# A change to a kernel

A Trainium2 kernel in raw Bass. Each change is traced through the code before it is run; then its result is given, and at the end why.

## The inputs

From the reference program:

~~~python
kernel_name = 'mk_macaron_d1_jaxref_r8_90f061'
~~~

The reference program's inputs, by name, type and shape:

~~~text
L0_attn_x: float32 [8, 1024, 128]
L0_attn_W_in: float32 [128, 772]
L0_attn_conv_w: float32 [512, 4]
L0_attn_conv_b: float32 [512]
L0_attn_dt_bias: float32 [4]
L0_attn_A_log: float32 [4]
L0_attn_D: float32 [4]
L0_attn_norm_w: float32 [256]
L0_attn_W_out: float32 [256, 128]
L0_ffn_router_w: float32 [8, 128]
L0_ffn_w_gate: float32 [8, 128, 256]
L0_ffn_w_up: float32 [8, 128, 256]
L0_ffn_w_down: float32 [8, 256, 128]
~~~

## The kernel

This version passes the check below. Parts that the changes do not touch are left out, as marked.

~~~python
import concourse.bass as bass
from concourse import mybir
from contextlib import ExitStack
P = 128
D = 128
BATCH, SEQ = 8, 1024
N = BATCH * SEQ
TILES = N // P
E = 8
H = 256
XB = 4
T = 512
HALF = TILES // 2
SLOTS = N // T + E - 1
REGION = N // 2 + T
WROW = 2 * H + 2 * D
LN_EPS = 1e-5
INNER = 2 * D
HEADS, HD = 4, 64
STATE = 128
CONV = INNER + 2 * STATE
CH = CONV // P
CONV_K = 4
ZW = INNER + HEADS
CT = SEQ // P
FLOOR = -110.0
# ... lines 27 to 29 left out
i32 = mybir.dt.int32
ALU = mybir.AluOpType
ACT = mybir.ActivationFunctionType
AX = mybir.AxisListType
ds = bass.ds
class Chain:
    def __init__(self, eng, sem, base=0):
        self.eng, self.sem, self.base, self.n = eng, sem, base, 0
    def __call__(self, ins):
        ins.then_inc(self.sem, 1)
        self.n += 1
        self.eng.wait_ge(self.sem, self.base + self.n)
def bc(ap, shape):
    return ap.broadcast_to(shape)
def build(nc, io, out):
    ctx = ExitStack()
    with ctx:
        def sb(name, shape, dt=fp32):
            return ctx.enter_context(nc.sbuf_tensor(name, shape, dt))
        def sem(name):
            return ctx.enter_context(nc.semaphore(name))
        banks = [ctx.enter_context(nc.psum_tensor(f"bank{i}", [P, 512], fp32)) for i in range(8)]
# ... lines 52 to 57 left out
        after = sb("after", [P, P])
        ones = sb("ones", [P, P])
# ... lines 60 to 64 left out
        zeros = sb("zeros", [P, T // P * D])
        slot_no = sb("slot_no", [P, SLOTS])
        rw_sb = sb("rw_sb", [D, E])
# ... lines 68 to 74 left out
        w_dram = nc.dram_tensor("w_split", (E * P, 2 * WROW), fp32, kind="Internal").ap()
        xd_dram = [nc.dram_tensor(f"x_dispatched{h}", (E * REGION, D), fp32, kind="Internal").ap() for h in range(2)]
        yd_dram = [nc.dram_tensor(f"y_dispatched{h}", (SLOTS * T, D), fp32, kind="Internal").ap() for h in range(2)]
        class MixerWeights:
            STEPS = CONV_K + 2
            def __init__(self, tb):
                self.w_in = tb("w_in", [D, ZW + CONV])
                self.cw = tb("conv_w_rows", [D, CONV_K, CONV])
                self.scaled = tb("w_scaled", [D, CONV])
                self.norm_w = tb("norm_w", [P, 2])
                self.s_in = sem("mixer_weights_in")
                self.s_a = sem("mixer_a_exp")
                self.s_al = sem("mixer_a_clamped")
                self.s_chain = sem("mixer_weights_chain")
            def load(self, sp):
                for to, of in ((self.w_in[:], io["W_in"]), (self.cw[:], io["conv_wT"].partition_broadcast(P)),
                               (conv_b[:], io["conv_bT"]), (w_out[:], io["W_out"].rearrange("(c p) d -> p c d", p=P)),
                               (self.norm_w[:], io["norm_wT"]), (dt_bias[:], io["dt_bias"].partition_broadcast(P)),
                               (neg_a[:], io["A_log"].partition_broadcast(P)), (d_skip[:], io["D"].partition_broadcast(P))):
                    sp.dma_start(to, of).then_inc(self.s_in, 16)
            def start(self, dve):
                self.c = Chain(dve, self.s_chain)
                dve.wait_ge(self.s_in, 16 * 8)
            def split(self, high, low, of):
                self.c(nc.vector.tensor_copy(high, of))
                self.c(nc.vector.tensor_tensor(low, of, high.bitcast(fp32), ALU.subtract))
            def dve(self, dve, step):
                c = self.c
                if step < CONV_K:
                    c(nc.vector.tensor_tensor(self.scaled[:], self.w_in[:, INNER:INNER + CONV], self.cw[:, step, :], ALU.mult))
                    self.split(wc[0][:, step, :], wc[1][:, step, :], self.scaled[:])
                elif step == CONV_K:
                    for to, of in ((slice(0, INNER), slice(0, INNER)), (slice(INNER, ZW), slice(INNER + CONV, ZW + CONV))):
                        self.split(wz[0][:, to], wz[1][:, to], self.w_in[:, of])
                else:
                    for k in range(2):
                        c(nc.vector.tensor_scalar(w_out[:, k, :], w_out[:, k, :], self.norm_w[:, k:k + 1], None, ALU.mult))
                    nc.vector.tensor_scalar(neg_a[:], neg_a[:], 88.0, None, ALU.min).then_inc(self.s_al, 1)
            def act_end(self, act):
                act.wait_ge(self.s_al, 1)
                nc.scalar.activation(neg_a[:], neg_a[:], ACT.Exp).then_inc(self.s_a, 1)
            def dve_end(self, dve):
                dve.wait_ge(self.s_a, 1)
                self.c(nc.vector.tensor_scalar(neg_a[:], neg_a[:], -1.0, None, ALU.mult))
        class Setup:
            def __init__(self, tb):
                self.w_raw = tb("w_raw", [P, 2, WROW])
                self.w_two = [tb(f"w_two{i}", [P, 2 * WROW], f32r) for i in range(2)]
                self.s_x = [sem(f"x_loaded{b}") for b in range(BATCH // 2)]
                self.s_rw = sem("router_loaded")
                self.s_const = sem("constants_made")
                self.s_raw = [sem("raw_loaded0"), sem("raw_loaded1")]
                self.s_high = sem("weights_high")
                self.s_split = sem("weights_split")
                self.s_wst = [sem("weights_stored0"), sem("weights_stored1")]
            def sp(self, sp):
                for b in range(BATCH):
                    sp.dma_start(x_sb[:, CT * b:CT * b + CT, :],
                                 io["x"][b * SEQ:(b + 1) * SEQ, :].rearrange("(t p) d -> p t d", p=P)).then_inc(self.s_x[b // 2], 16)
                    if b == 0:
                        sp.dma_start(rw_sb[:], io["router_wT"]).then_inc(self.s_rw, 16)
                mixer_weights.load(sp)
                for e in range(E):
# ... lines 138 to 144 left out
            def act(self, act, q):
                act.wait_ge(self.s_split, q + 1)
                act.dma_start(w_dram[q * P:(q + 1) * P, :], self.w_two[q % 2][:].bitcast(fp32)).then_inc(self.s_wst[q % 2], 16)
            def act_end(self, act):
                for i in range(2):
                    act.wait_ge(self.s_wst[i], 16 * E // 2)
            def dve(self, dve, e):
                dve.wait_ge(self.s_raw[e % 2], 48 * (e // 2 + 1))
                if e >= 2:
                    dve.wait_ge(self.s_wst[e % 2], 16 * (e // 2))
                w = self.w_two[e % 2]
                nc.vector.tensor_copy(w[:, 0:WROW], self.w_raw[:, e % 2, :]).then_inc(self.s_high, 1)
                dve.wait_ge(self.s_high, e + 1)
                nc.vector.tensor_tensor(w[:, WROW:], self.w_raw[:, e % 2, :], w[:, 0:WROW].bitcast(fp32),
                                        ALU.subtract).then_inc(self.s_split, 1)
            def pool(self, pool):
                c = Chain(pool, sem("constants_chain"))
                nc.gpsimd.memset(ones[:], 1.0)
                nc.gpsimd.memset(ones_bf[:], 1.0)
                nc.gpsimd.memset(ident[:], 0.0)
                nc.gpsimd.memset(earlier8[:], 1.0)
                nc.gpsimd.memset(zeros[:], 0.0)
                c(nc.gpsimd.memset(region_step[:], float(REGION)))
                up = dict(pattern=[[1, P]], base=0, channel_multiplier=-1, fill=0.0)
                down = dict(pattern=[[-1, P]], base=0, channel_multiplier=1)
                nc.gpsimd.affine_select(out=ident[:], in_=ident[:], compare_op=ALU.not_equal, fill=1.0, **down)
                nc.gpsimd.affine_select(out=before_bf[:], in_=ones_bf[:], compare_op=ALU.is_gt, **up)
                nc.gpsimd.affine_select(out=upto[:], in_=ones[:], compare_op=ALU.is_ge, **up)
                nc.gpsimd.affine_select(out=after[:], in_=ones[:], compare_op=ALU.is_gt, fill=0.0, **down)
                nc.gpsimd.affine_select(out=earlier8[:], in_=earlier8[:], compare_op=ALU.is_gt,
                                        pattern=[[1, E], [-1, E]], base=0, channel_multiplier=0, fill=0.0)
                nc.gpsimd.memset(region_step[:, 0:1], 0.0)
                for to, pattern, base in ((rank8, [[-1, E]], E), (thresh, [[T, N // 2 // T]], 0), (slot_no, [[1, SLOTS]], 0),
                                          (region, [[REGION, E]], 0)):
                    last = nc.gpsimd.iota(to[:], pattern=pattern, base=base, channel_multiplier=0,
                                          allow_small_or_imprecise_dtypes=True)
                c(last)
                pool.sem_inc(self.s_const, 1)
        gate = sb("gate", [P, 2, TILES])
        slot_at = sb("slot_at", [P, 2, 2, SLOTS], i32)
        row = [sb("row1", [P, TILES], i32), sb("row2", [P, TILES], i32)]
        row_y = [sb("row_y1", [P, TILES], i32), sb("row_y2", [P, TILES], i32)]
        def rsqrt(c, r, v, tmp):
            c(nc.vector.tensor_scalar(r.bitcast(i32), v.bitcast(i32), -0.5, float(0x5F3759DF), ALU.mult, ALU.add))
            for _ in range(3):
                c(nc.vector.tensor_tensor(tmp, r, r, ALU.mult))
                c(nc.vector.scalar_tensor_tensor(out=tmp, in0=tmp, scalar=-0.5, in1=v, op0=ALU.mult, op1=ALU.mult))
                c(nc.vector.scalar_tensor_tensor(out=r, in0=tmp, scalar=1.5, in1=r, op0=ALU.add, op1=ALU.mult))
        def scatter(t, sent):
            for k in range(2):
                nc.gpsimd.indirect_dma_start(out=xd_dram[t // HALF], in_=xn_sb[:, t, :], in_offset=None,
                                             out_offset=bass.IndirectOffsetOnAxis(ap=row[k][:, t:t + 1], axis=0)
                                             ).then_inc(sent, 16)
        def gather(t, to, back):
            for k in range(2):
                nc.gpsimd.indirect_dma_start(out=to[k][:], out_offset=None, in_=yd_dram[t // HALF],
                                             in_offset=bass.IndirectOffsetOnAxis(ap=row_y[k][:, t:t + 1], axis=0)
                                             ).then_inc(back, 16)
        class Combine:
            s_back = [sem(f"rows_back{i}") for i in range(4)]
            s_one = sem("first_added")
            s_both = sem("both_added")
            def __init__(self, tb, layer):
                self.shift = TILES * layer
                self.y_in = [[tb(f"y_in{i}{k}", [P, D]) for k in range(2)] for i in range(4)]
            def wait_done(self, eng, tiles):
                eng.wait_ge(self.s_both, tiles + self.shift)
            def pool(self, pool, t):
                n = t + self.shift
                if n >= 4:
                    pool.wait_ge(self.s_both, n - 3)
                gather(t, self.y_in[n % 4], self.s_back[n % 4])
            def dve(self, dve, t):
                n = t + self.shift
                dve.wait_ge(self.s_back[n % 4], 32 * (n // 4 + 1))
                y = self.y_in[n % 4]
                nc.vector.scalar_tensor_tensor(out=x_sb[:, t, :], in0=y[0][:], scalar=gate[:, 0, t:t + 1],
                                               in1=x_sb[:, t, :], op0=ALU.mult, op1=ALU.add).then_inc(self.s_one, 1)
                dve.wait_ge(self.s_one, n + 1)
                nc.vector.scalar_tensor_tensor(out=x_sb[:, t, :], in0=y[1][:], scalar=gate[:, 1, t:t + 1],
                                               in1=x_sb[:, t, :], op0=ALU.mult, op1=ALU.add).then_inc(self.s_both, 1)
        def route(tag):
            with ExitStack() as tmp:
                tb = lambda name, shape, dt=fp32: tmp.enter_context(nc.sbuf_tensor(f"{tag}_{name}", shape, dt))
                route_in(tag, tb, Setup(tb) if tag == "r1" else None)
        def route_in(tag, tb, setup):
            G = 8
            Q = TILES // G
            QH = Q // 2
# ... lines 234 to 279 left out
            with nc.Block() as block:
                @block.vector
                def _(dve):
# ... lines 283 to 334 left out
                    def slots(h):
# ... lines 336 to 341 left out
                        c(nc.vector.tensor_tensor(cmp8t[:], bc(count[:].unsqueeze(2), ns), bc(thresh[:].unsqueeze(1), ns), ALU.is_gt))
                        c(nc.vector.tensor_reduce(need[:], cmp8t[:], AX.X, ALU.add))
                        c(nc.vector.tensor_reduce(total[:], need[:], AX.X, ALU.add))
                        c(nc.vector.tensor_tensor(cmp8[:], bc(need[:].unsqueeze(1), [P, E, E]), earlier8[:], ALU.mult))
                        c(nc.vector.tensor_reduce(first[:], cmp8[:], AX.X, ALU.add))
                        c(nc.vector.scalar_tensor_tensor(out=offset[:], in0=first[:], scalar=-float(T), in1=region[:],
                                                         op0=ALU.mult, op1=ALU.add))
# ... lines 349 to 389 left out
                def _(act):
                    def norm(q):
                        i = q % 2
                        act.wait_ge(s_ms, q + 1)
                        for j in range(G):
                            last = nc.scalar.activation(xn_sb[:, G * q + j, :], x_sb[:, G * q + j, :], ACT.Identity,
                                                        bias=shift[:, i, j:j + 1], scale=rstd[:, i, j:j + 1])
                        last.then_inc(s_xn, 1)
                    def xT_copy(q):
                        if q >= 2:
                            act.wait_ge(s_lg, q - 1)
                        for h in range(2):
                            act.wait_ge(s_tr, 2 * q + h + 1)
                            nc.scalar.activation(xT[q % 2][:, 512 * h:512 * h + 512], b_x[q % 2][h][:], ACT.Copy
                                                 ).then_inc(s_xT, 1)
                    if setup:
                        act.wait_ge(setup.s_x[0], 32)
                    norm(0)
                    norm(1)
                    xT_copy(0)
                    for q in range(Q):
                        if q + 1 < Q:
                            xT_copy(q + 1)
                        if q + 2 < Q:
                            if setup:
                                act.wait_ge(setup.s_x[(q + 2) // 2], 32)
                            norm(q + 2)
                        if setup and q >= 1:
                            setup.act(act, q - 1)
                    if setup:
                        setup.act(act, Q - 1)
                    act.wait_ge(s_selb, Q)
                    nc.scalar.activation(gate[:], best[:], ACT.Sigmoid).then_inc(s_gt, 1)
                    if setup:
                        setup.act_end(act)
                @block.tensor
                def _(pe):
                    def turn(q):
                        pe.wait_ge(s_xn, q + 1)
                        for h in range(2):
                            if q >= 2:
                                pe.wait_ge(s_xT, 2 * (q - 2) + h + 1)
                            for j in range(4):
                                last = pe.transpose(b_x[q % 2][h][:, j * P:(j + 1) * P], xn_sb[:, G * q + 4 * h + j, :], ident[:])
                            last.then_inc(s_tr, 1)
                    def logits(q):
                        pe.wait_ge(s_xT, 2 * q + 2)
                        if q >= 2:
                            pe.wait_ge(s_selb, q - 1)
                        for j in range(G):
                            last = pe.matmul(b_l[q % 2][:, j * E:(j + 1) * E], xT[q % 2][:, j * P:(j + 1) * P], rw_sb[:],
                                             start=True, stop=True)
                        last.then_inc(s_lg, 1)
                    def counts(q):
                        pe.wait_ge(s_selb, q + 1)
                        if q >= 2:
                            pe.wait_ge(s_row, q - 1)
                        if q == QH:
                            pe.wait_ge(s_tread, 1)
                        s = selb[q % 2]
                        out3 = b_p[q % 2][:, 0:G * E]
                        pe.matmul(out3, before_bf[:], s[:].rearrange("p t e -> p (t e)"), start=True, stop=False)
                        if q % QH:
                            pe.matmul(out3.rearrange("p (t e) -> p t e", e=E), ones_bf[:],
                                      bc(carry[q % 2][:].unsqueeze(1), [P, G, E]), start=False, stop=False)
                        for j in range(G - 1):
                            last = pe.matmul(b_p[q % 2][:, (j + 1) * E:G * E].rearrange("p (t e) -> p t e", e=E), ones_bf[:],
                                             bc(s[:, j:j + 1, :], [P, G - 1 - j, E]), start=False, stop=(j == G - 2))
                        last.then_inc(s_cnt, 1)
                    if setup:
                        pe.wait_ge(setup.s_const, 1)
                        pe.wait_ge(setup.s_rw, 16)
                    turn(0)
                    turn(1)
                    logits(0)
                    for q in range(Q):
                        if q + 1 < Q:
                            logits(q + 1)
                        counts(q)
                        if q % QH == QH - 1:
                            pe.wait_ge(s_row, q + 1)
                            pe.matmul(b_p[0][:, G * E:G * E + E], ones_bf[:], carry[(q + 1) % 2][:], start=True,
                                      stop=True).then_inc(s_total, 1)
                        if q + 2 < Q:
                            turn(q + 2)
                @block.gpsimd
                def _(pool):
                    if setup:
                        setup.pool(pool)
                    for t in range(HALF):
                        if t % G == 0:
                            pool.wait_ge(s_row, t // G + 1)
                        scatter(t, s_sent)
                    pool.wait_ge(s_sent, 16 * 2 * HALF)
                @block.sync
                def _(sp):
                    if setup:
                        setup.sp(sp)
                    for h in range(2):
                        sp.wait_ge(s_pad, h + 1)
                        for e in range(E):
                            at_e = sp.value_load(pad_at[0:1, h, e:e + 1], min_val=0, max_val=E * REGION - T)
                            sp.dma_start(xd_dram[h][ds(at_e, T), :].rearrange("(p j) d -> p (j d)", p=P),
                                         zeros[:]).then_inc(s_pw, 16)
                    sp.wait_ge(s_pw, 16 * 2 * E)
        def experts(tag, besides):
            with ExitStack() as tmp:
                experts_in(tag, besides, lambda name, shape, dt=fp32: tmp.enter_context(nc.sbuf_tensor(f"{tag}_{name}", shape, dt)))
        def experts_in(tag, besides, tb):
# ... lines 499 to 524 left out
            combine = Combine(tb, int(tag == "f2"))
            yd = [y.rearrange("(t p j) d -> t p j d", p=P, j=4) for y in yd_dram]
            TOTAL = 2 * SLOTS
            LAST = TOTAL - 1
            COMBINE = SLOTS + 4
            b_x, b_g, b_u, b_d, b_o = banks[0], banks[1:3], banks[3:5], banks[5], banks[6]
            with nc.Block() as block:
                @block.sync
                def _(sp):
                    def load(t, s):
                        h, n = divmod(t, SLOTS)
                        if t == SLOTS:
                            sp.wait_ge(s_sent, 16 * 2 * HALF)
                        at = sp.value_load(slot_at[0:1, h, 1, n:n + 1], min_val=0, max_val=E * REGION - T)
                        sp.dma_start(xr[s][:], xd_dram[h][ds(at, T), :].rearrange("(p j) d -> p j d", p=P)).then_inc(s_xr[s], 16)
                    def load_weights(t):
                        if t >= 3:
                            sp.wait_ge(s_dn, t - 2)
                        h, n = divmod(t, SLOTS)
                        at = sp.value_load(slot_at[0:1, h, 0, n:n + 1], min_val=0, max_val=(E - 1) * P)
                        sp.dma_start(w_slot[t % 3][:].bitcast(fp32), w_dram[ds(at, P), :]).then_inc(s_w[t % 3], 16)
                    def store(t, s):
                        sp.wait_ge(s_yr, t + 1)
                        sp.dma_start(yd[t // SLOTS][t % SLOTS], yr[s][:]).then_inc(s_yo[s], 16)
                    for t in range(XB):
                        load(t, t)
                        if t < 3:
                            load_weights(t)
                    for t in range(XB, TOTAL + XB + 2):
                        if t < TOTAL:
                            sp.wait_ge(s_tr, t - XB + 1)
                            load(t, t % XB)
                        if t - 1 < TOTAL:
                            load_weights(t - 1)
                        if t >= XB + 2:
                            store(t - XB - 2, t % 2)
                    for s in range(2):
                        sp.wait_ge(s_yo[s], 16 * ((TOTAL + 1 - s) // 2))
                @block.gpsimd
                def _(pool):
                    for t in range(HALF, TILES):
                        scatter(t, s_sent)
                    pool.wait_ge(s_sent, 16 * 2 * HALF)
                    for s in range(2):
                        pool.wait_ge(s_yo[s], 16 * ((SLOTS + 1 - s) // 2))
                    for t in range(HALF):
                        combine.pool(pool, t)
                @block.tensor
                def _(pe):
                    def turn(t):
                        s = t % XB
                        pe.wait_ge(s_xr[s], 16 * (t // XB + 1))
                        if not isinstance(t, int) or t >= 1:
                            pe.wait_ge(s_xl, t)
                        for j in range(4):
                            last = pe.transpose(b_x[:, j * P:(j + 1) * P], xr[s][:, j, :], ident[:])
                        last.then_inc(s_tr, 1)
                    def gate_up(t, s, half, later):
                        w = w_slot[t % 3]
                        pe.wait_ge(s_w[t % 3], 16 * (t // 3 + 1))
                        pe.wait_ge(s_xl, t + 1)
                        for c in range(2):
                            if later:
                                pe.wait_ge(s_hf, 2 * t - 1 + c)
                            for bank, at in ((b_g[c], c * P), (b_u[c], H + c * P)):
                                high, low = w[:, at:at + P], w[:, WROW + at:WROW + at + P]
                                pe.matmul(bank[:], high, xh[s][:], start=True, stop=False)
                                pe.matmul(bank[:], high, xl[s][:], start=False, stop=False)
                                last = pe.matmul(bank[:], low, xh[s][:], start=False, stop=True)
                            last.then_inc(s_gu, 1)
                    def down(t, s, later):
                        w = w_slot[t % 3]
                        if later:
                            pe.wait_ge(s_oT, t)
                        for c in range(2):
                            pe.wait_ge(s_hl, 2 * t + c + 1)
                            at = 2 * H + c * D
                            high, low = w[:, at:at + D], w[:, WROW + at:WROW + at + D]
                            pe.matmul(b_d[:], high, hh[s][c][:], start=(c == 0), stop=False)
                            pe.matmul(b_d[:], high, hl[s][c][:], start=False, stop=False)
                            last = pe.matmul(b_d[:], low, hh[s][c][:], start=False, stop=(c == 1))
                        last.then_inc(s_dn, 1)
                    def turn_out(t, later):
                        pe.wait_ge(s_oT, t + 1)
                        if later:
                            pe.wait_ge(s_yr, t)
                        for j in range(4):
                            last = pe.transpose(b_o[:, j * P:(j + 1) * P], oT[t % 2][:, j * P:(j + 1) * P], ident[:])
                        last.then_inc(s_ot, 1)
                    turn(0)
                    for t in range(TOTAL):
                        s = t % 2
                        if t < LAST:
                            turn(t + 1)
                        gate_up(t, s, t // 2, t >= 1)
                        if t >= 1:
                            down(t - 1, 1 - s, t >= 2)
                        if t >= 2:
                            turn_out(t - 2, t >= 3)
                    down(LAST, LAST % 2, True)
                    turn_out(LAST - 1, True)
                    turn_out(LAST, True)
                @block.scalar
                def _(act):
                    def x_high(t, s, later):
                        act.wait_ge(s_tr, t + 1)
                        if later:
                            act.wait_ge(s_gu, 2 * t - 2)
                        nc.scalar.activation(xh[s][:], b_x[:], ACT.Copy).then_inc(s_xh, 1)
                    def silu(t, later):
                        for c in range(2):
                            act.wait_ge(s_gu, 2 * t + c + 1)
                            if later:
                                act.wait_ge(s_hf, 2 * t - 1 + c)
                            nc.scalar.activation(sg[c][:], b_g[c][:], ACT.Silu).then_inc(s_sg, 1)
                    def down_copy(t):
                        act.wait_ge(s_dn, t + 1)
                        if t >= 2:
                            act.wait_ge(s_ot, t - 1)
                        nc.scalar.activation(oT[t % 2][:], b_d[:], ACT.Copy).then_inc(s_oT, 1)
                    def out_copy(t, s, later2):
                        act.wait_ge(s_ot, t + 1)
                        if later2:
                            act.wait_ge(s_yo[s], later2)
                        nc.scalar.activation(yr[s][:].rearrange("p j d -> p (j d)"), b_o[:], ACT.Copy).then_inc(s_yr, 1)
                    x_high(0, 0, False)
                    for t in range(TOTAL):
                        s = t % 2
                        if t < LAST:
                            x_high(t + 1, 1 - s, t + 1 >= 2)
                        silu(t, t >= 1)
                        if t >= 1:
                            down_copy(t - 1)
                        if t >= 2:
                            out_copy(t - 2, s, 16 * ((t - 2) // 2))
                    down_copy(LAST)
                    out_copy(LAST - 1, 1 - LAST % 2, 16 * ((LAST - 1) // 2))
                    out_copy(LAST, LAST % 2, 16 * (LAST // 2))
                    if besides:
                        besides.act_end(act)
                @block.vector
                def _(dve):
                    def x_low(t, s):
                        dve.wait_ge(s_xh, t + 1)
                        nc.vector.tensor_tensor(xl[s][:], b_x[:], xh[s][:].bitcast(fp32), ALU.subtract).then_inc(s_xl, 1)
                    def hidden(t, s, later):
                        for c in range(2):
                            dve.wait_ge(s_sg, 2 * t + c + 1)
                            if t >= 1:
                                dve.wait_ge(s_hl, 2 * t + c - 1)
                            nc.vector.tensor_tensor(hf[c][:], sg[c][:], b_u[c][:], ALU.mult).then_inc(s_hf, 1)
                        if later:
                            dve.wait_ge(s_dn, t - 1)
                        for c in range(2):
                            dve.wait_ge(s_hf, 2 * t + c + 1)
                            nc.vector.tensor_copy(hh[s][c][:], hf[c][:]).then_inc(s_hh, 1)
                        for c in range(2):
                            dve.wait_ge(s_hh, 2 * t + c + 1)
                            nc.vector.tensor_tensor(hl[s][c][:], hf[c][:], hh[s][c][:].bitcast(fp32),
                                                    ALU.subtract).then_inc(s_hl, 1)
                    x_low(0, 0)
                    if besides:
                        besides.start(dve)
                    for t in range(TOTAL):
                        s = t % 2
                        if t < LAST:
                            x_low(t + 1, 1 - s)
                        hidden(t, s, t >= 2)
                        if besides and 2 <= t < 2 + besides.STEPS:
                            besides.dve(dve, t - 2)
                        if 0 <= t - COMBINE < HALF // 2:
                            for n in range(2):
                                combine.dve(dve, 2 * (t - COMBINE) + n)
                    combine.wait_done(dve, HALF)
                    if besides:
                        besides.dve_end(dve)
        def mixer(tmp):
            def tb(name, shape, dt=fp32):
                return tmp.enter_context(nc.sbuf_tensor(name, shape, dt))
# ... lines 704 to 777 left out
            B = BATCH
            groups = [(k, h) for h in range(2) for k in range(CH)]
            CONVS = [[(1, 3)], [(1, 4)], [(1, 5)], [(1, 6)], [(1, 7)], [], [(2, 0), (2, 1)], [(2, 2)]]
            ZSTEPS = CT // 2
            AHEAD = 2 * CT + 4
            with nc.Block() as block:
                @block.gpsimd
                def _(pool):
                    nc.gpsimd.memset(xTb[0][:, 0:4].bitcast(fp32), 0.0).then_inc(s_zz, 1)
                    nc.gpsimd.memset(xTb[1][:, 0:4].bitcast(fp32), 0.0).then_inc(s_zz, 1)
                    def mask(t):
                        b, c = divmod(t, CT)
                        pool.wait_ge(s_da, b + 1)
                        if t >= 2:
                            pool.wait_ge(s_sg, t - 1)
                        nc.gpsimd.tensor_tensor(dam[t % 2][:], bc(da[b % 2][:, c, :].unsqueeze(2), [P, HEADS, P]),
                                                bc(upto[:].unsqueeze(1), [P, HEADS, P]), ALU.mult).then_inc(s_dm, 1)
                    def skip(t):
                        pool.wait_ge(s_tc, t + 1)
                        if t >= 2:
                            pool.wait_ge(s_y, t - 1)
                        nc.gpsimd.tensor_tensor(xsd[t % 2][:], tok[t % 2][:, 0:INNER].rearrange("p (h d) -> p h d", d=HD),
                                                bc(d_skip[:].unsqueeze(2), [P, HEADS, HD]), ALU.mult).then_inc(s_xd, 1)
                    mask(0)
                    skip(0)
                    for t in range(TILES):
                        if t + 1 < TILES:
                            mask(t + 1)
                            skip(t + 1)
                        if HALF <= t + AHEAD + 2 < TILES:
                            combine.pool(pool, t + AHEAD + 2)
                @block.tensor
                def _(pe):
                    def turn(b):
                        for h in range(2):
                            pe.wait_ge(s_xn, 2 * b + h + 1)
                            if b or h:
                                pe.wait_ge(s_ce, 8 * b)
                            for j in range(4):
                                last = pe.transpose(b_acc[h][:, j * P:(j + 1) * P], xn_sb[:, CT * b + 4 * h + j, :], ident[:])
                            last.then_inc(s_tr, 1)
                    def conv(b, g, first_tap=0, last_tap=CONV_K - 1):
                        n = 8 * b + g
                        k, h = groups[g]
                        if first_tap == 0:
                            pe.wait_ge(s_xl, 2 * b + 2)
                            if g >= 2:
                                pe.wait_ge(s_ce, n - 1)
# ... lines 826 to 833 left out
                    def zdt(b, c):
                        n = CT * b + c
                        pe.wait_ge(s_xl, 2 * b + 2)
                        z_bank_free(pe)
                        at = 4 + P * c
# ... lines 839 to 843 left out
                    def z_bank_free(pe):
                        if used[0]:
                            pe.wait_ge(s_zc, used[0])
                        if used[1]:
                            pe.wait_ge(s_q2, used[1])
                    def front(t):
                        b, c = divmod(t, CT)
# ... lines 851 to 860 left out
                        pe.matmul(b_tok[:, at + HEADS:at + 2 * HEADS], ones[:], da[b % 2][:, c, :], start=True,
                                  stop=True).then_inc(s_tk, 1)
                        if t >= 1:
                            pe.wait_ge(s_gm, t)
                        pe.matmul(b_g[:, 0:P], cs[2][:, cols], cs[3][:, cols], start=True, stop=True).then_inc(s_g, 1)
                        pe.wait_ge(s_dm, t + 1)
                        pe.matmul(b_seg[:], after[:], dam[t % 2][:].rearrange("p h i -> p (h i)"), start=True,
# ... lines 868 to 935 left out
                    def x_high(b):
                        for h in range(2):
                            act.wait_ge(s_tr, 2 * b + h + 1)
                            if b:
                                act.wait_ge(s_z, CT * b)
                                act.wait_ge(s_cv, 8 * b)
                            nc.scalar.activation(xTb[0][:, 4 + 512 * h:516 + 512 * h], b_acc[h][:], ACT.Copy).then_inc(s_xh, 1)
                    def norm(b, h):
                        act.wait_ge(s_lv, b + 1)
                        for t in range(CT * b + 4 * h, CT * b + 4 * h + 4):
                            last = nc.scalar.activation(xn_sb[:, t, :], x_sb[:, t, :], ACT.Identity,
                                                        bias=shb[:, t % CT:t % CT + 1], scale=rsb[:, t % CT:t % CT + 1])
                        last.then_inc(s_xn, 1)
# ... lines 949 to 956 left out
                    def z_copy(b, c):
                        act.wait_ge(s_z, CT * b + c + 1)
                        nc.scalar.activation(zr[b % 2][:, c, :], b_z[:, 0:ZW], ACT.Copy).then_inc(s_zc, 1)
# ... lines 960 to 967 left out
                    def dt_exp(b):
                        act.wait_ge(s_d0, b + 1)
                        nc.scalar.activation(e2[:], e1[:], ACT.Exp, scale=-1.0).then_inc(s_d1, 1)
# ... lines 971 to 993 left out
                    def out_copy(t):
                        b, c = divmod(t, CT)
                        act.wait_ge(s_o, t + 1)
                        nc.scalar.activation(ob[b % 2][:, c, :], b_z[:, 0:D], ACT.Copy).then_inc(s_oc, 1)
                        if t >= 1:
                            act.wait_ge(s_q2, t)
                        nc.scalar.activation(junk2[:], b_z[:, 0:D], ACT.Square,
                                             accum_out=ssq2[b % 2][:, c:c + 1]).then_inc(s_q2, 1)
# ... lines 1002 to 1063 left out
                    def x_low(b):
                        for h in range(2):
                            dve.wait_ge(s_xh, 2 * b + h + 1)
                            cols = slice(4 + 512 * h, 516 + 512 * h)
                            nc.vector.tensor_tensor(xTb[1][:, cols], b_acc[h][:], xTb[0][:, cols].bitcast(fp32),
                                                    ALU.subtract).then_inc(s_xl, 1)
# ... lines 1070 to 1195 left out
                def _(pool):
                    for t in range(HALF, TILES):
                        combine.pool(pool, t)
                @block.vector
                def _(dve):
                    for t in range(HALF, TILES):
                        combine.dve(dve, t)
                @block.sync
                def _(sp):
                    for b in range(BATCH):
                        combine.wait_done(sp, CT * (b + 1))
                        sp.dma_start(out[b * SEQ:(b + 1) * SEQ, :].rearrange("(t p) d -> p t d", p=P),
                                     x_sb[:, CT * b:CT * b + CT, :]).then_inc(s_out, 16)
                    sp.wait_ge(s_out, 16 * BATCH)
        with ExitStack() as tmp:
            mixer_weights = MixerWeights(lambda name, shape, dt=fp32: tmp.enter_context(nc.sbuf_tensor(name, shape, dt)))
# ... lines 1212 to 1218 left out
_INS = ['x', 'router_wT', 'w_gate', 'w_up', 'w_down', 'W_in', 'conv_wT', 'conv_bT', 'dt_bias', 'A_log', 'D', 'norm_wT', 'W_out']
def kernel(**inputs):
# ... lines 1221 to 1231 left out
    for name in _INS:
        a = np.ascontiguousarray(given[name])
        arrays[f"in_{name}_dram"] = a
        io[name] = nc.dram_tensor(f"in_{name}_dram", a.shape, mybir.dt.from_np(a.dtype), kind="ExternalInput").ap()
    out = nc.dram_tensor("out_dram", (N, D), fp32, kind="ExternalOutput").ap()
# ... lines 1237 to 1240 left out
~~~

## The check

Each version is built for the chip and then run in the instruction-level simulator with its race detector on. The run must end, and the outputs must be finite and agree with the reference within bounds. A version can fail by a data race, a semaphore race, a deadlock, NaN or inf, wrong values, a read of memory that it has not written, or a refusal by the build. The simulator fills memory that was never written with NaN and refuses most reads of bytes that still belong to an earlier tile.

## Change 1, to the kernel above

~~~diff
--- before.py
+++ after.py
@@ -181,6 +181,7 @@
                 c(last)
                 pool.sem_inc(self.s_const, 1)
         gate = sb("gate", [P, 2, TILES])
+        slots_used = sb("slots_used", [P, 2], i32)
         slot_at = sb("slot_at", [P, 2, 2, SLOTS], i32)
         row = [sb("row1", [P, TILES], i32), sb("row2", [P, TILES], i32)]
         row_y = [sb("row_y1", [P, TILES], i32), sb("row_y2", [P, TILES], i32)]
@@ -342,6 +343,7 @@
                         c(nc.vector.tensor_tensor(cmp8t[:], bc(count[:].unsqueeze(2), ns), bc(thresh[:].unsqueeze(1), ns), ALU.is_gt))
                         c(nc.vector.tensor_reduce(need[:], cmp8t[:], AX.X, ALU.add))
                         c(nc.vector.tensor_reduce(total[:], need[:], AX.X, ALU.add))
+                        c(nc.vector.tensor_copy(slots_used[:, h:h + 1], total[:]))
                         c(nc.vector.tensor_tensor(cmp8[:], bc(need[:].unsqueeze(1), [P, E, E]), earlier8[:], ALU.mult))
                         c(nc.vector.tensor_reduce(first[:], cmp8[:], AX.X, ALU.add))
                         c(nc.vector.scalar_tensor_tensor(out=offset[:], in0=first[:], scalar=-float(T), in1=region[:],
@@ -525,39 +527,67 @@
             combine = Combine(tb, int(tag == "f2"))
             yd = [y.rearrange("(t p j) d -> t p j d", p=P, j=4) for y in yd_dram]
             TOTAL = 2 * SLOTS
+            MIN_SLOTS = N // T
             LAST = TOTAL - 1
             COMBINE = SLOTS + 4
             b_x, b_g, b_u, b_d, b_o = banks[0], banks[1:3], banks[3:5], banks[5], banks[6]
+            class Used:
+                def __init__(self, eng):
+                    self.eng = eng
+                    self.used = [eng.alloc_register(f"{tag}_used{h}") for h in range(2)]
+                    for h in range(2):
+                        eng.reg_load(self.used[h], slots_used[0:1, h:h + 1])
+                def __call__(self, t, piece):
+                    h, n = divmod(t, SLOTS)
+                    if n < MIN_SLOTS:
+                        piece(True)
+                        return
+                    with self.eng.If_cmp(self.used[h], n, "IS_GT"):
+                        piece(True)
+                    with self.eng.Else():
+                        piece(False)
             with nc.Block() as block:
                 @block.sync
                 def _(sp):
-                    def load(t, s):
+                    used = Used(sp)
+                    def load(t, real):
                         h, n = divmod(t, SLOTS)
+                        s = t % XB
+                        if t >= XB:
+                            sp.wait_ge(s_tr, t - XB + 1)
                         if t == SLOTS:
                             sp.wait_ge(s_sent, 16 * 2 * HALF)
-                        at = sp.value_load(slot_at[0:1, h, 1, n:n + 1], min_val=0, max_val=E * REGION - T)
-                        sp.dma_start(xr[s][:], xd_dram[h][ds(at, T), :].rearrange("(p j) d -> p j d", p=P)).then_inc(s_xr[s], 16)
-                    def load_weights(t):
+                        if real:
+                            at = sp.value_load(slot_at[0:1, h, 1, n:n + 1], min_val=0, max_val=E * REGION - T)
+                            sp.dma_start(xr[s][:], xd_dram[h][ds(at, T), :].rearrange("(p j) d -> p j d", p=P)).then_inc(s_xr[s], 16)
+                        else:
+                            sp.sem_inc(s_xr[s], 16)
+                    def load_weights(t, real):
+                        h, n = divmod(t, SLOTS)
                         if t >= 3:
                             sp.wait_ge(s_dn, t - 2)
-                        h, n = divmod(t, SLOTS)
-                        at = sp.value_load(slot_at[0:1, h, 0, n:n + 1], min_val=0, max_val=(E - 1) * P)
-                        sp.dma_start(w_slot[t % 3][:].bitcast(fp32), w_dram[ds(at, P), :]).then_inc(s_w[t % 3], 16)
-                    def store(t, s):
+                        if real:
+                            at = sp.value_load(slot_at[0:1, h, 0, n:n + 1], min_val=0, max_val=(E - 1) * P)
+                            sp.dma_start(w_slot[t % 3][:].bitcast(fp32), w_dram[ds(at, P), :]).then_inc(s_w[t % 3], 16)
+                        else:
+                            sp.sem_inc(s_w[t % 3], 16)
+                    def store(t, real):
                         sp.wait_ge(s_yr, t + 1)
-                        sp.dma_start(yd[t // SLOTS][t % SLOTS], yr[s][:]).then_inc(s_yo[s], 16)
+                        if t >= 2:
+                            sp.wait_ge(s_yo[t % 2], 16 * (t // 2))
+                        of = yr[t % 2][:] if real else zeros[:].rearrange("p (j d) -> p j d", d=D)
+                        sp.dma_start(yd[t // SLOTS][t % SLOTS], of).then_inc(s_yo[t % 2], 16)
                     for t in range(XB):
-                        load(t, t)
+                        load(t, True)
                         if t < 3:
-                            load_weights(t)
+                            load_weights(t, True)
                     for t in range(XB, TOTAL + XB + 2):
                         if t < TOTAL:
-                            sp.wait_ge(s_tr, t - XB + 1)
-                            load(t, t % XB)
+                            used(t, lambda real: load(t, real))
                         if t - 1 < TOTAL:
-                            load_weights(t - 1)
+                            used(t - 1, lambda real: load_weights(t - 1, real))
                         if t >= XB + 2:
-                            store(t - XB - 2, t % 2)
+                            used(t - XB - 2, lambda real: store(t - XB - 2, real))
                     for s in range(2):
                         sp.wait_ge(s_yo[s], 16 * ((TOTAL + 1 - s) // 2))
                 @block.gpsimd
@@ -571,125 +601,148 @@
                         combine.pool(pool, t)
                 @block.tensor
                 def _(pe):
-                    def turn(t):
+                    def skip(bank, signal):
+                        pe.matmul(bank[0:E, 0:E], rw_sb[:], rw_sb[:], start=True, stop=True).then_inc(signal, 1)
+                    def turn(t, real=True):
                         s = t % XB
                         pe.wait_ge(s_xr[s], 16 * (t // XB + 1))
                         if not isinstance(t, int) or t >= 1:
                             pe.wait_ge(s_xl, t)
+                        if not real:
+                            skip(b_x, s_tr)
+                            return
                         for j in range(4):
                             last = pe.transpose(b_x[:, j * P:(j + 1) * P], xr[s][:, j, :], ident[:])
                         last.then_inc(s_tr, 1)
-                    def gate_up(t, s, half, later):
+                    def gate_up(t, s, later, real):
                         w = w_slot[t % 3]
                         pe.wait_ge(s_w[t % 3], 16 * (t // 3 + 1))
                         pe.wait_ge(s_xl, t + 1)
                         for c in range(2):
                             if later:
                                 pe.wait_ge(s_hf, 2 * t - 1 + c)
+                            if not real:
+                                skip(b_g[c], s_gu)
+                                continue
                             for bank, at in ((b_g[c], c * P), (b_u[c], H + c * P)):
                                 high, low = w[:, at:at + P], w[:, WROW + at:WROW + at + P]
                                 pe.matmul(bank[:], high, xh[s][:], start=True, stop=False)
                                 pe.matmul(bank[:], high, xl[s][:], start=False, stop=False)
                                 last = pe.matmul(bank[:], low, xh[s][:], start=False, stop=True)
                             last.then_inc(s_gu, 1)
-                    def down(t, s, later):
+                    def down(t, s, later, real):
                         w = w_slot[t % 3]
                         if later:
                             pe.wait_ge(s_oT, t)
                         for c in range(2):
                             pe.wait_ge(s_hl, 2 * t + c + 1)
+                            if not real:
+                                continue
                             at = 2 * H + c * D
                             high, low = w[:, at:at + D], w[:, WROW + at:WROW + at + D]
                             pe.matmul(b_d[:], high, hh[s][c][:], start=(c == 0), stop=False)
                             pe.matmul(b_d[:], high, hl[s][c][:], start=False, stop=False)
                             last = pe.matmul(b_d[:], low, hh[s][c][:], start=False, stop=(c == 1))
-                        last.then_inc(s_dn, 1)
-                    def turn_out(t, later):
+                        if real:
+                            last.then_inc(s_dn, 1)
+                        else:
+                            skip(b_d, s_dn)
+                    def turn_out(t, later, real):
                         pe.wait_ge(s_oT, t + 1)
                         if later:
                             pe.wait_ge(s_yr, t)
+                        if not real:
+                            skip(b_o, s_ot)
+                            return
                         for j in range(4):
                             last = pe.transpose(b_o[:, j * P:(j + 1) * P], oT[t % 2][:, j * P:(j + 1) * P], ident[:])
                         last.then_inc(s_ot, 1)
+                    used = Used(pe)
                     turn(0)
-                    for t in range(TOTAL):
-                        s = t % 2
+                    for t in range(TOTAL + 2):
                         if t < LAST:
-                            turn(t + 1)
-                        gate_up(t, s, t // 2, t >= 1)
-                        if t >= 1:
-                            down(t - 1, 1 - s, t >= 2)
+                            used(t + 1, lambda real: turn(t + 1, real))
+                        if t <= LAST:
+                            used(t, lambda real: gate_up(t, t % 2, t >= 1, real))
+                        if 1 <= t <= LAST + 1:
+                            used(t - 1, lambda real: down(t - 1, (t - 1) % 2, t >= 2, real))
                         if t >= 2:
-                            turn_out(t - 2, t >= 3)
-                    down(LAST, LAST % 2, True)
-                    turn_out(LAST - 1, True)
-                    turn_out(LAST, True)
+                            used(t - 2, lambda real: turn_out(t - 2, t >= 3, real))
                 @block.scalar
                 def _(act):
-                    def x_high(t, s, later):
+                    def run(real, signal, out_, in_, func):
+                        if real:
+                            nc.scalar.activation(out_, in_, func).then_inc(signal, 1)
+                        else:
+                            nc.scalar.activation(out_[:, 0:1], ones[:, 0:1], ACT.Copy).then_inc(signal, 1)
+                    def x_high(t, s, later, real=True):
                         act.wait_ge(s_tr, t + 1)
                         if later:
                             act.wait_ge(s_gu, 2 * t - 2)
-                        nc.scalar.activation(xh[s][:], b_x[:], ACT.Copy).then_inc(s_xh, 1)
-                    def silu(t, later):
+                        run(real, s_xh, xh[s][:], b_x[:], ACT.Copy)
+                    def silu(t, later, real):
                         for c in range(2):
                             act.wait_ge(s_gu, 2 * t + c + 1)
                             if later:
                                 act.wait_ge(s_hf, 2 * t - 1 + c)
-                            nc.scalar.activation(sg[c][:], b_g[c][:], ACT.Silu).then_inc(s_sg, 1)
-                    def down_copy(t):
+                            run(real, s_sg, sg[c][:], b_g[c][:], ACT.Silu)
+                    def down_copy(t, real):
                         act.wait_ge(s_dn, t + 1)
                         if t >= 2:
                             act.wait_ge(s_ot, t - 1)
-                        nc.scalar.activation(oT[t % 2][:], b_d[:], ACT.Copy).then_inc(s_oT, 1)
-                    def out_copy(t, s, later2):
+                        run(real, s_oT, oT[t % 2][:], b_d[:], ACT.Copy)
+                    def out_copy(t, s, later2, real):
                         act.wait_ge(s_ot, t + 1)
                         if later2:
                             act.wait_ge(s_yo[s], later2)
-                        nc.scalar.activation(yr[s][:].rearrange("p j d -> p (j d)"), b_o[:], ACT.Copy).then_inc(s_yr, 1)
+                        run(real, s_yr, yr[s][:].rearrange("p j d -> p (j d)"), b_o[:], ACT.Copy)
+                    used = Used(act)
                     x_high(0, 0, False)
-                    for t in range(TOTAL):
-                        s = t % 2
+                    for t in range(TOTAL + 2):
                         if t < LAST:
-                            x_high(t + 1, 1 - s, t + 1 >= 2)
-                        silu(t, t >= 1)
-                        if t >= 1:
-                            down_copy(t - 1)
+                            used(t + 1, lambda real: x_high(t + 1, (t + 1) % 2, t >= 1, real))
+                        if t <= LAST:
+                            used(t, lambda real: silu(t, t >= 1, real))
+                        if 1 <= t <= LAST + 1:
+                            used(t - 1, lambda real: down_copy(t - 1, real))
                         if t >= 2:
-                            out_copy(t - 2, s, 16 * ((t - 2) // 2))
-                    down_copy(LAST)
-                    out_copy(LAST - 1, 1 - LAST % 2, 16 * ((LAST - 1) // 2))
-                    out_copy(LAST, LAST % 2, 16 * (LAST // 2))
+                            used(t - 2, lambda real: out_copy(t - 2, t % 2, 16 * ((t - 2) // 2), real))
                     if besides:
                         besides.act_end(act)
                 @block.vector
                 def _(dve):
-                    def x_low(t, s):
+                    def run(real, signal, out_, in0, in1, op):
+                        if real:
+                            nc.vector.tensor_tensor(out_, in0, in1, op).then_inc(signal, 1)
+                        else:
+                            nc.vector.tensor_copy(out_[:, 0:1], ones[:, 0:1]).then_inc(signal, 1)
+                    def x_low(t, s, real=True):
                         dve.wait_ge(s_xh, t + 1)
-                        nc.vector.tensor_tensor(xl[s][:], b_x[:], xh[s][:].bitcast(fp32), ALU.subtract).then_inc(s_xl, 1)
-                    def hidden(t, s, later):
+                        run(real, s_xl, xl[s][:], b_x[:], xh[s][:].bitcast(fp32), ALU.subtract)
+                    def hidden(t, s, later, real):
                         for c in range(2):
                             dve.wait_ge(s_sg, 2 * t + c + 1)
                             if t >= 1:
                                 dve.wait_ge(s_hl, 2 * t + c - 1)
-                            nc.vector.tensor_tensor(hf[c][:], sg[c][:], b_u[c][:], ALU.mult).then_inc(s_hf, 1)
+                            run(real, s_hf, hf[c][:], sg[c][:], b_u[c][:], ALU.mult)
                         if later:
                             dve.wait_ge(s_dn, t - 1)
                         for c in range(2):
                             dve.wait_ge(s_hf, 2 * t + c + 1)
-                            nc.vector.tensor_copy(hh[s][c][:], hf[c][:]).then_inc(s_hh, 1)
+                            width = T if real else 1
+                            nc.vector.tensor_copy(hh[s][c][:, 0:width], hf[c][:, 0:width]).then_inc(s_hh, 1)
                         for c in range(2):
                             dve.wait_ge(s_hh, 2 * t + c + 1)
-                            nc.vector.tensor_tensor(hl[s][c][:], hf[c][:], hh[s][c][:].bitcast(fp32),
-                                                    ALU.subtract).then_inc(s_hl, 1)
+                            run(real, s_hl, hl[s][c][:], hf[c][:], hh[s][c][:].bitcast(fp32), ALU.subtract)
+                    used = Used(dve)
                     x_low(0, 0)
                     if besides:
                         besides.start(dve)
                     for t in range(TOTAL):
                         s = t % 2
                         if t < LAST:
-                            x_low(t + 1, 1 - s)
-                        hidden(t, s, t >= 2)
+                            used(t + 1, lambda real: x_low(t + 1, 1 - s, real))
+                        used(t, lambda real: hidden(t, s, t >= 2, real))
                         if besides and 2 <= t < 2 + besides.STEPS:
                             besides.dve(dve, t - 2)
                         if 0 <= t - COMBINE < HALF // 2:
~~~

### Trace

1. Hunks in order.
 - `slots_used`: a new [P, 2] i32 SBUF tensor, 8 bytes per partition.
 - `slots(h)`: a chained `tensor_copy` from `total` into column h.
 - `MIN_SLOTS` and `Used`: two registers per engine, loaded from `slots_used[0:1, h]`, and a branch for slots n >= 16.
 - SP: `load`, `load_weights` and `store` get a skipped form, touching `s_xr`, `s_w`, `s_yo` and `zeros`. `store` gets a wait.
 - PE: skipped forms issue one [E, E] matmul from `rw_sb` into `b_x`, `b_g`, `b_d` or `b_o`. Tail calls fold into `range(TOTAL + 2)`.
 - ACT and DVE: skipped forms write one column from `ones`, or copy one column of `hf` to `hh`.

2. Is `slots_used` the right number? N = 8192, T = 512, E = 8, so SLOTS = 23 and TOTAL = 46. `thresh` holds N // 2 // T = 8 multiples of 512. `ALU.is_gt` summed gives ceil(count/512) per expert, and a second sum gives `total`. One half has 4096 tokens with two picks each, hence 8192 rows and at least 16 slots, which equals MIN_SLOTS = N // T = 16. The most is 16 + 7 = 23. `earlier8` keeps e1 - e2 > 0, so `first` counts earlier experts' slots and the used slots run from 0 to total - 1. "IS_GT" with n takes exactly those. Small integers convert exactly to i32.

3. Who writes `slots_used` before the registers read it? The new line is inside the `Chain`, which waits on each instruction. Route's SP waits `s_pad` for h = 0 and 1, and the expert code is in a later `nc.Block()`. The declarations and remainder of `slots` are left out; the printed reduces write `total` directly before the copy. Partition 0 is also where `slot_at[0:1, ...]` is read. The second route writes in a later block than the first layer's readers, so each layer gets its own count.

4. SP, first trips: t = 0..3 call `load(t, True)` without an `s_tr` wait; then t = 4 waits `s_tr` >= 1, as before. Middle: t = 16, possibly skipped, waits `s_tr` >= 13 before `sp.sem_inc(s_xr[0], 16)`. Can that increment mix with the DMA of t = 12? `turn(12)` waited `s_xr[0]` >= 64 before signalling `s_tr` = 13, so the DMA had landed in full. The increment brings 80, and PE waits 16*(16//4+1) = 80. The next use, t = 20, waits `s_tr` >= 17, after PE consumed 80. No increment can stand in for another.

5. Same question for `s_w`. Skipped t = 16 waits `s_dn` >= 14, so `down(13)` is over and `gate_up(13)` had waited `s_w[1]` >= 80. The new value is 96, and `gate_up(16)` waits 16*(5+1) = 96. The weights are untouched and no skipped matmul reads them. At t = 23 the slot number is n = 0, taken unconditionally, so the `s_sent` wait remains on every path.

6. `store`: the added `sp.wait_ge(s_yo[t % 2], 16 * (t // 2))`. At t = 2 it wants 16, from store 0; at t = 45 it wants 352 = 16*22, from the 22 odd stores before it. Could it hang? Those DMAs were issued earlier on the same queue, and real `out_copy(t)` needs the same count before `s_yr`. Pool waits 16*12 and 16*11 for half 0: stores 0..22 give 12 even and 11 odd. Since a skipped store still sends a DMA, the counts hold. `zeros` is [128, 512], giving [128, 4, 128], the shape of `yr`; setup's pool memset filled it.

7. Loop tails. PE at t = 46: no `turn`, no `gate_up`; `down(45)`, then `turn_out(44)`. At t = 47: `turn_out(45)`. This is the removed tail's order. ACT at 46 runs `down_copy(45)` and `out_copy(44, 0, 352)`; at 47 `out_copy(45, 1, 352)`, the removed values. SP still ends at store 45. Each lambda is called at once, so late binding of `t` does no harm.

8. Do all skipped stages signal as often as real ones? `turn` 1 to `s_tr`; `gate_up` 2 to `s_gu`; `down` 1 to `s_dn`, after both `s_hl` waits; `turn_out` 1 to `s_ot`. ACT's `run` gives one each to `s_xh`, `s_sg` (twice), `s_oT`, `s_yr`. DVE gives `s_xl` 1, and `s_hf`, `s_hh`, `s_hl` 2 each. All waits stand outside the `real` test. Each engine reads the same words, so branches agree and no signal is missing.

9. PSUM at a real-to-skipped edge, t = 15 then 16. Can the skip in `b_g[c]` hit a bank still read? It waits `s_hf` >= 31 + c, the multiply of t = 15, which waited that `silu`. `b_x`: `s_xl` >= 16, so `x_low(15)` is done and so is its `x_high`. `b_d`: `s_oT` >= 16, so `down_copy(15)` is done. `b_o`: `s_yr` >= 16, so `out_copy(15)` is done. Every bank is quiet on arrival.

10. Does a skip's `start=True` disturb an accumulation? The Trainium skill's PSUM page says that such a matmul clears the written-bits of the whole bank in its quadrants. `gate_up` closes its groups before `last.then_inc`, and `down`'s group over c = 0, 1 ends before any skip into `b_d`. Real work at t = 23 starts each bank with `start=True` (or transposes), and full-width writes follow. No partial sum is open.

11. Skip operand legality: `rw_sb` is [128, 8] fp32, so `rw_sb.T @ rw_sb` is [8, 8], fitting `bank[0:E, 0:E]`. It was loaded under `setup.s_rw` in the first route and is allocated outside the temporary stacks. ACT and DVE take `ones`, also persistent and set in setup, in SBUF with one free element. No pool engine touches PSUM.

12. Skipped writes against earlier readers. `xh[0]` at t = 16: ACT waits `s_gu` >= 30, so `gate_up(14)` has read it. `xl[0]` follows through `s_xh`. `hf[c]`: waits `s_hl` >= 31 + c, the low part of t = 15. `hh[0]` and `hl[0]`: `s_dn` >= 15, `down(14)`. `oT[0]`: `s_ot` >= 15. `yr[0]`: `s_yo[0]` >= 128, stores 0..14 even, eight of them. Is DVE's copy of `hf[:, 0:1]` a stale same-engine read, as the VectorE page warns? `dve.wait_ge(s_hf, 2 * t + c + 1)` stands between.

13. Unwritten data: the skipped copy reads column 0 just written; nothing else in a skipped slot is read wide. Its `yd` rows become zero, and tokens are placed only in used slots by step 2; the index lines in `place` are left out. At t = 23 every tile that this slot writes is rewritten in full.

14. Branch bodies contain their own `value_load` and its use, so no register value crosses a branch. How the builder accepts `If_cmp` and `Else` on PE, ACT and DVE is not settled by the printed lines; the Trainium skill does not say. This remains the residual risk.

15. Weighing: no fault was found. The riskiest new access is the mixed `sem_inc` and DMA signalling on `s_xr`, closed by `sp.wait_ge(s_tr, t - XB + 1)`; next the PSUM skip, closed by the `s_hf` and `s_oT` waits. The forecast is a pass.

Verdict before the run: it passes the check (chance of passing: 84 in 100).

### Result

The version passed the check.

## Why change 1 passed

A near version failed with a semaphore race:

~~~text
SemaphoreRace: PE (I-4840) increments semaphore 148:f1_gate_up from 38 to 39 and is not ordered after Activation (I-6510)'s wait for it >= 38, which can be met by PE (I-4766) (incremented it to 38) and also by this update: on hardware the wait may pass after either.
~~~

From that version to this one (the hunks that bear on the fault; 6 others are left out):

~~~diff
--- before.py
+++ after.py
@@ -602,4 +602,6 @@
                 @block.tensor
                 def _(pe):
+                    def skip(bank, signal):
+                        pe.matmul(bank[0:E, 0:E], rw_sb[:], rw_sb[:], start=True, stop=True).then_inc(signal, 1)
                     def turn(t, real=True):
                         s = t % XB
@@ -621,5 +623,5 @@
                                 pe.wait_ge(s_hf, 2 * t - 1 + c)
                             if not real:
-                                pe.sem_inc(s_gu, 1)
+                                skip(b_g[c], s_gu)
                                 continue
                             for bank, at in ((b_g[c], c * P), (b_u[c], H + c * P)):
~~~

The easiest place to break is a skipped `gate_up` following a real one. `gate_up(19)`, c = 0, waits `s_w[1]`, `s_xl` >= 20 and `s_hf` >= 37, the last being the first multiply of slot 18. That last wait orders it after `silu(18)`, c = 0, but none of the three orders it after the Activation wait for 38.

`skip(b_g[c], s_gu)` keeps this right. The increment rides on a matmul, so it comes behind the earlier matmul that raises `s_gu` to 38. The Trainium skill's TensorE page says matmuls complete in program order, and its PSUM page says engine-attached updates fire on completion.

The near version had `pe.sem_inc(s_gu, 1)` there. The PSUM page says the sequencer waits only for dispatch of earlier engine instructions, so the increment can overtake a matmul in flight.

By count, I-4766 (to 38) is slot 18, c = 1, and I-4840 (38 to 39) is slot 19, c = 0. Likely slot 18 was real and 19 skipped. The wait is `silu(18)`, c = 1, or `x_high(20)`, which also needs 2 * 20 - 2 = 38; the message does not say which. On a chip an early pass of the `silu` wait could read `b_g[1]` unfinished (not run).

The deciding rule, that a wait must not be met by either of two unordered updates, comes from the message. The hunks shown change no wait; only the kind of increment differs in them.

The trace in hindsight. The forecast was right, but the deciding point was missed. Step 8 counted signals ("no signal is missing") without asking whether a skipped increment can overtake a real one; equal counts also held in the near version. Steps 4 and 5 did ask that for SP, and their 64, 80 and 96 recount correctly. Step 9's bank waits and step 12's buffer waits also recount.

Step 13 is false in "nothing else in a skipped slot is read wide": the skipped `store` reads all 512 columns of `zeros`, and `skip` reads all of `rw_sb`. Both are written earlier, so it is harmless.

The pass settles step 14's doubt about `If_cmp` and `Else` in the build and simulator. Its "no register value crosses a branch" holds only for the `value_load` results: the two `Used` registers are loaded once and serve every branch. Step 3 leaned on left-out parts of `slots`, and step 13 on `place`.

To carry over. When a skipped branch must still signal, check that its increment stays ordered behind the real ones that a wait on the same semaphore counts, or behind that wait, as well as the counts. A sequencer `sem_inc` on PE can overtake a matmul's increment; one carried by a matmul cannot.
